# A change to a kernel

A Trainium2 kernel in raw Bass. Each change is traced through the code before it is run; then its result is given, and at the end why.

## The inputs

From the reference program:

~~~python
kernel_name = 'mk_cond_resid_d4_seqx_r2_4bebe5'
~~~

The reference program's inputs, by name, type and shape:

~~~text
x: float32 [32, 128, 2048]
cond_128: float32 [32, 128]
fside_S_0: float32 [128]
L0_cond_W0: float32 [128, 128]
L0_cond_b0: float32 [128]
L0_cond_W1: float32 [128, 128]
L0_cond_b1: float32 [128]
L0_cond_W2: float32 [128, 8]
L0_cond_b2: float32 [8]
L0_cond_weight: float32 [8, 128, 128, 1]
L0_cond_bias_k: float32 [8, 128]
L1_cond_weight: float32 [128, 32, 9]
L1_cond_c_weight: float32 [128, 128]
L2_cond_W0: float32 [128, 128]
L2_cond_b0: float32 [128]
L2_cond_W1: float32 [128, 128]
L2_cond_b1: float32 [128]
L2_cond_W2: float32 [128, 8]
L2_cond_b2: float32 [8]
L2_cond_weight: float32 [8, 128, 128, 1]
L2_cond_bias_k: float32 [8, 128]
L3_cond_W0: float32 [128, 128]
L3_cond_b0: float32 [128]
L3_cond_W1: float32 [128, 128]
L3_cond_b1: float32 [128]
L3_cond_W2: float32 [128, 8]
L3_cond_b2: float32 [8]
L3_cond_weight: float32 [8, 128, 128, 1]
L3_cond_bias_k: float32 [8, 128]
~~~

## The kernel

This version passes the check below.

~~~python
from contextlib import ExitStack
import concourse.bass as bass
from concourse import mybir
F32 = mybir.dt.float32
F32R = mybir.dt.float32r
ALU = mybir.AluOpType
ACT = mybir.ActivationFunctionType
AX_X = mybir.AxisListType.X
P = 128
B = 32
L = 2048
K = 8
PH = 4
G = 4
CG = P // G
T = L // PH
TAPS = 9
SHIFTS = 3
NL = 3
OG = 16
NOG = P // OG
EARLY_MIXES = 11
DMA = 16
PAIR = 2
UNITS = B // PAIR * PH
X_LOAD, X_SPLIT, LAYER0, X1_SPLIT, CONV, X2_SPLIT, OUTPUT, STORE = 8, 7, 6, 1, 0, -5, -6, -7
FIRST, LAST = -X_LOAD, UNITS - 1 - STORE
BODY = 8
LOOP_FROM, LOOP_TO = 2 * BODY, UNITS - BODY - 1
C_C0, C_D, C_E = 0, 4, 12
COLS = 16
N_COND, N_W0, N_B0, N_B1 = 0, B, B + NL * P, B + NL * P + NL
N_W1 = N_B1 + NL
N_W2 = N_W1 + NL * P
NET_COLS = N_W2 + NL * K
class Step:
    def __init__(self, i, r):
        self.i, self.r = i, r
        self.known = isinstance(i, int)
        self.u = BODY * i + r if self.known else None
    def has(self, lead):
        return not self.known or 0 <= self.u + lead < UNITS
    def is_first(self, lead, unit=0):
        return self.known and self.u + lead == unit
    def quarter(self, lead):
        return (self.r + lead) % PH
    def side(self, lead):
        return (self.r + lead) % 2
    def pair_side(self, lead):
        return (self.r + lead) // PH % 2
    def count(self, per, lead, extra=0):
        return self.i * (BODY * per) + (per * (self.r + lead) + extra)
    def uses(self, per, lead, extra=0):
        return self.i * (BODY // 2 * per) + (per * ((self.r + lead) // 2) + extra)
    def pairs(self, per, lead, extra=0):
        return self.i * (BODY // PH * per) + (per * ((self.r + lead) // PH) + extra)
def wait(eng, semaphore, value):
    if not isinstance(value, int) or value > 0:
        eng.wait_ge(semaphore, value)
def units_of(s, lead):
    unit = s.u + lead - (UNITS - 2 * PH) if s.known else -1
    if 0 <= unit < PH:
        late = [s.u + unit, s.u + unit + 1] if unit < PH // 2 else []
        return [Step(u // BODY, u % BODY) for u in late]
    return [s] if s.has(lead) else []
def vector_takes_x2_hi(s):
    return s.known and s.u + X2_SPLIT >= UNITS - 2 * PH
def share(s, total, first, end):
    if not s.known or not first <= s.u < end:
        return range(0)
    return range(total * (s.u - first) // (end - first), total * (s.u + 1 - first) // (end - first))
def mixes_of(s):
    return [EARLY_MIXES + n for n in share(s, NL * NOG - EARLY_MIXES, -LAYER0, -LAYER0 // 2)]
def pairs_of(s):
    return share(s, B // PAIR, -LAYER0 // 2, 0)
def run_steps(eng, body, first=FIRST):
    for u in range(first, LOOP_FROM):
        body(Step(u // BODY, u % BODY))
    with eng.Fori(LOOP_FROM // BODY, (LOOP_TO + 1) // BODY) as i:
        for r in range(BODY):
            body(Step(i, r))
    for u in range(LOOP_TO + 1, LAST + 1):
        body(Step(u // BODY, u % BODY))
def cond_resid_kernel(nc, x, net, rows, consts, mix, bias, conv, c_weight, out):
    with ExitStack() as ctx:
        def sb(name, shape, dt=F32):
            return ctx.enter_context(nc.sbuf_tensor(name, shape, dt))
        def sem(name):
            return ctx.enter_context(nc.semaphore(name))
        def two(name, shape, dt=F32):
            return [sb(f"{name}{j}", shape, dt) for j in range(2)]
        x_sb = two("x_sb", [P, PAIR, T])
        x_hi = two("x_hi", [P, PAIR, T], F32R)
        x_lo = two("x_lo", [P, PAIR, T], F32R)
        x1_chan = two("x1_chan", [P, PAIR, T])
        x1_poly = two("x1_poly", [P, G, PAIR, T])
        x1_hi = two("x1_hi", [P, PAIR, T + 2], F32R)
        x1_lo = two("x1_lo", [P, PAIR, T + 2], F32R)
        x2_poly = two("x2_poly", [P, PAIR, T])
        x2_chan = two("x2_chan", [P, PH, PAIR, T])
        x2_hi = two("x2_hi", [P, PAIR, T], F32R)
        x2_lo = two("x2_lo", [P, PAIR, T], F32R)
        y_sb = two("y_sb", [P, PAIR, T])
        a0_hi = two("a0_hi", [P, PAIR, P], F32R)
        a0_lo = two("a0_lo", [P, PAIR, P], F32R)
        m_hi = two("m_hi", [P, PAIR, P], F32R)
        m_lo = two("m_lo", [P, PAIR, P], F32R)
        cur = two("cur", [P, COLS])
        a0_all = sb("a0_all", [P, B, P])
        m_all = sb("m_all", [P, B, P])
        conv_hi = sb("conv_hi", [P, G, SHIFTS, P], F32R)
        conv_lo = sb("conv_lo", [P, G, SHIFTS, P], F32R)
        c0_all = sb("c0_all", [P, B + PAIR])
        c2_all = sb("c2_all", [P, B])
        c3_all = sb("c3_all", [P, B])
        d_all = sb("d_all", [P, B, G])
        e_all = sb("e_all", [P, B])
        consts_sb = sb("consts_sb", [P, P + OG])
        eye_sb, mask_sb = consts_sb[:, 0:P], consts_sb[:, P:P + OG]
        rows_sb = sb("rows_sb", [1, NL * K + G * P])
        b2_row, fside_row = rows_sb[:, 0:NL * K], rows_sb[:, NL * K:].rearrange("p (g m) -> p g m", g=G)
        bias_sb = sb("bias_sb", [K, NL, P])
        ones_sb = sb("ones_sb", [1, B])
        hid0 = sb("hid0", [P, NL, B])
        hid1 = sb("hid1", [P, NL, B])
        lmax = sb("lmax", [B, NL])
        lsub = sb("lsub", [B, NL, K])
        lexp = sb("lexp", [B, NL, K])
        lsum = sb("lsum", [B, NL])
        linv = sb("linv", [B, NL])
        att = sb("att", [B, NL, K, OG])
        att_hi = sb("att_hi", [P, NL, B], F32R)
        att_lo = sb("att_lo", [P, NL, B])
        att_t = sb("att_t", [K, NL, B])
        def part(buf, pattern, at, size):
            return buf[:].rearrange(pattern)[:, at:at + size]
        late = (x1_poly[1], "p g b t -> p (g b t)")
        conv_f = part(*late, 0, G * SHIFTS * P).rearrange("p (g s m) -> p g s m", g=G, s=SHIFTS)
        cw_sb = part(*late, 1536, G * P).rearrange("p (g m) -> p g m", g=G)
        def halves(hi, lo, at):
            return [b[:, at:at + B * OG].rearrange("p (b o) -> p b o", b=B) for b in (hi, lo)]
        flat = "p b t -> p (b t)"
        spare = [buf[1][:].rearrange(flat) for buf in (x1_hi, x1_lo)]
        after_a0 = [buf[0][:].rearrange(flat) for buf in (x1_hi, x1_lo)]
        spread = [halves(*spare, 0), halves(*spare, B * OG), halves(*after_a0, 0)]
        def by_og(buf):
            return part(buf, flat, 0, NOG * P).rearrange("p (g m) -> p g m", g=NOG)
        mix_f = [by_og(y_sb[0]), by_og(x2_poly[0]), by_og(x2_poly[1])]
        mix_parts = [(by_og(x1_hi[0]), by_og(x1_lo[0])), (by_og(x2_hi[0]), by_og(x2_lo[0])),
                     (by_og(x2_hi[1]), by_og(x2_lo[1]))]
        net_sb = part(y_sb[1], flat, 0, NET_COLS)
        cond_sb = net_sb[:, N_COND:N_COND + B]
        w0_sb = net_sb[:, N_W0:N_W0 + NL * P].rearrange("p (n m) -> p n m", n=NL)
        w1_sb = net_sb[:, N_W1:N_W1 + NL * P].rearrange("p (n m) -> p n m", n=NL)
        w2_sb = net_sb[:, N_W2:N_W2 + NL * K].rearrange("p (n k) -> p n k", n=NL)
        b0_sb, b1_sb = net_sb[:, N_B0:N_B0 + NL], net_sb[:, N_B1:N_B1 + NL]
        a23_all = [buf[:].rearrange("p q b t -> p (q b t)").rearrange("p (n m) -> p n m", n=B)
                   for buf in x2_chan]
        def banks(name):
            return ctx.enter_context(nc.psum_tensor(name, [P, PAIR, 512], F32))
        l0_ps = banks("l0_ps")
        cv_ps = banks("cv_ps")
        y_ps = banks("y_ps")
        mix_ps = banks("mix_ps")
        net_loaded = sem("net_loaded")
        net2_loaded = sem("net2_loaded")
        consts_loaded = sem("consts_loaded")
        mix_loaded = [sem(f"mix_loaded{n}") for n in range(NL)]
        bias_loaded = sem("bias_loaded")
        conv_loaded = sem("conv_loaded")
        x_loaded = [sem(f"x_loaded{j}") for j in range(2)]
        remap1 = [sem(f"remap1_{j}") for j in range(2)]
        remap2 = [sem(f"remap2_{j}") for j in range(2)]
        stored = [sem(f"stored{j}") for j in range(2)]
        ones_set = sem("ones_set")
        chain = sem("chain")
        pool_chain = sem("pool_chain")
        gelus = sem("gelus")
        logits_less_max = sem("logits_less_max")
        att_ready = sem("att_ready")
        att_split = sem("att_split")
        att_t_ready = sem("att_t_ready")
        spread_hi = [sem(f"spread_hi{n}") for n in range(NL)]
        spread_lo = [sem(f"spread_lo{n}") for n in range(NL)]
        mix_split = [sem(f"mix_split{n}") for n in range(NL)]
        setup_pe = sem("setup_pe")
        exp_done = sem("exp_done")
        mix_made = sem("mix_made")
        mix_out = sem("mix_out")
        bias_out = sem("bias_out")
        m_made = sem("m_made")
        m_out = sem("m_out")
        e_out = sem("e_out")
        zero_cols = sem("zero_cols")
        zero_consts = sem("zero_consts")
        conv_split = sem("conv_split")
        cur_set = sem("cur_set")
        a0_split = sem("a0_split")
        m_split = sem("m_split")
        x_hi_done = sem("x_hi_done")
        x_lo_done = sem("x_lo_done")
        l0_done = sem("l0_done")
        x1_out = sem("x1_out")
        x1_hi_done = sem("x1_hi_done")
        x1_lo_done = sem("x1_lo_done")
        conv_done = sem("conv_done")
        x2_out = sem("x2_out")
        x2_hi_done = sem("x2_hi_done")
        x2_lo_done = sem("x2_lo_done")
        y_done = sem("y_done")
        y_out = sem("y_out")
        ROWS_DMA = 4 * DMA
        prep_ps = [mix_ps[:, 0, :], mix_ps[:, 1, :], cv_ps[:, 0, :], cv_ps[:, 1, :]]
        RING = len(prep_ps)
        att_ps = [l0_ps[:, 0, 0:B], l0_ps[:, 1, 0:B], l0_ps[:, 1, B:2 * B]]
        block = ctx.enter_context(nc.Block())
        def split_x2_hi(eng, s, op, *identity):
            j, m, p = s.side(X2_SPLIT), s.pair_side(X2_SPLIT), s.quarter(X2_SPLIT)
            if p == 0:
                for h in range(2):
                    eng.wait_ge(remap2[h], s.uses(ROWS_DMA, X2_SPLIT, 2 * ROWS_DMA))
            wait(eng, y_done, s.count(2, X2_SPLIT, -2))
            op(x2_hi[j][:], x2_chan[m][:, p], *identity).then_inc(x2_hi_done, 1)
        @block.sync
        def _(sp):
            def load(s):
                wait(sp, x_lo_done, s.count(1, X_LOAD, -1))
                sp.dma_start(x_sb[s.side(X_LOAD)][:],
                             x[bass.ds(s.pairs(PAIR, X_LOAD), PAIR), :, s.quarter(X_LOAD), :].rearrange(
                                 "b c t -> c b t")).then_inc(x_loaded[s.side(X_LOAD)], DMA)
            def store(s):
                wait(sp, y_out, s.count(2, STORE, 2))
                sp.dma_start(out[bass.ds(s.pairs(PAIR, STORE), PAIR), :, s.quarter(STORE), :].rearrange(
                    "b c t -> c b t"), y_sb[s.side(STORE)][:]).then_inc(stored[s.side(STORE)], DMA)
            sp.dma_start(net_sb[:, :N_W1], net[:, :N_W1]).then_inc(net_loaded, DMA)
            sp.dma_start(net_sb[:, N_W1:], net[:, N_W1:]).then_inc(net2_loaded, DMA)
            sp.dma_start(rows_sb[:], rows).then_inc(net2_loaded, DMA)
            sp.dma_start(consts_sb[:], consts).then_inc(consts_loaded, DMA)
            sp.dma_start(cw_sb, c_weight).then_inc(bias_loaded, DMA)
            sp.dma_start(bias_sb[:], bias).then_inc(bias_loaded, DMA)
            sp.dma_start(mix_f[0], mix[:, 0]).then_inc(mix_loaded[0], DMA)
            load(Step(-1, 0))
            for n in range(1, NL):
                sp.dma_start(mix_f[n], mix[:, n]).then_inc(mix_loaded[n], DMA)
            sp.dma_start(conv_f, conv).then_inc(conv_loaded, DMA)
            def step(s):
                if s.has(X_LOAD):
                    load(s)
                if s.has(LAYER0):
                    q, j = s.quarter(LAYER0), s.side(LAYER0)
                    wait(sp, x1_out, s.count(2, LAYER0, 2))
                    for g in range(G):
                        sp.dma_start(x1_poly[s.pair_side(LAYER0)][CG * q:CG * (q + 1), g],
                                     x1_chan[j][CG * g:CG * (g + 1)]).then_inc(remap1[j], DMA)
                for t in units_of(s, STORE):
                    store(t)
                if s.has(CONV):
                    g, j = s.quarter(CONV), s.side(CONV)
                    wait(sp, x2_out, s.count(2, CONV, 2))
                    for p in range(PH):
                        sp.dma_start(x2_chan[s.pair_side(CONV)][CG * g:CG * (g + 1), p],
                                     x2_poly[j][CG * p:CG * (p + 1)]).then_inc(remap2[j], DMA)
            run_steps(sp, step, FIRST + 1)
            for j in range(2):
                sp.wait_ge(stored[j], DMA * (UNITS // 2))
        @block.tensor
        def _(pe):
            pe.wait_ge(net_loaded, DMA)
            for n in range(NL):
                pe.matmul(y_ps[:, 0, B * n:B * (n + 1)], w0_sb[:, n, :], cond_sb, start=True,
                          stop=True).then_inc(setup_pe, 1)
            pe.wait_ge(net2_loaded, 2 * DMA)
            for n in range(NL):
                pe.wait_ge(gelus, n + 1)
                pe.matmul(y_ps[:, 1, B * n:B * (n + 1)], w1_sb[:, n, :], hid0[:, n, :], start=True,
                          stop=True).then_inc(setup_pe, 1)
            logits = y_ps[0:B, 0, 128:128 + NL * K]
            pe.wait_ge(ones_set, 1)
            pe.matmul(logits, ones_sb[:], b2_row, start=True, stop=False, skip_group_check=True)
            for n in range(NL):
                pe.wait_ge(gelus, NL + n + 1)
                mm = pe.matmul(logits[:, K * n:K * (n + 1)], hid1[:, n, :], w2_sb[:, n, :], start=False, stop=True,
                               skip_group_check=True)
            mm.then_inc(setup_pe, 1)
            pe.wait_ge(bias_loaded, 2 * DMA)
            for g in range(G):
                pe.matmul(y_ps[:, 1, 128 + B * g:128 + B * (g + 1)], cw_sb[:, g, :], cond_sb, start=True,
                          stop=False)
                pe.matmul(y_ps[:, 1, 128 + B * g:128 + B * (g + 1)], fside_row[:, g, :], ones_sb[:],
                          start=False, stop=True)
            pe.wait_ge(consts_loaded, DMA)
            for n in range(NL):
                pe.wait_ge(att_ready, 1 if n == 0 else 2)
                pe.matmul(att_ps[n], att[:, n].rearrange("b k o -> b (k o)"), eye_sb[0:B, 0:B], start=True,
                          stop=True).then_inc(setup_pe, 1)
            for n in range(NL):
                mm = pe.matmul(l0_ps[0:K, 1, 128 + B * n:128 + B * (n + 1)], att[:, n, :, 0], eye_sb[0:B, 0:B],
                               start=True, stop=True)
            mm.then_inc(setup_pe, 1)
            def mixture(n):
                layer, o = n // NOG, n % NOG
                if o == 0:
                    pe.wait_ge(mix_split[layer], 2)
                    pe.wait_ge(spread_hi[layer], 1)
                wait(pe, mix_out, n + 1 - RING)
                (w_hi, w_lo), (a_hi, a_lo) = mix_parts[layer], spread[layer]
                for k, (w, a) in enumerate(((w_hi, a_hi), (w_lo, a_hi), (w_hi, a_lo))):
                    if o == 0 and k == 2:
                        pe.wait_ge(spread_lo[layer], 1)
                    mm = pe.matmul(prep_ps[n % RING], w[:, o, :], a.rearrange("p b o -> p (b o)"), start=(k == 0),
                                   stop=(k == 2))
                mm.then_inc(mix_made, 1)
            def pair_product(m):
                if m == 0:
                    pe.wait_ge(mix_out, NL * NOG)
                    pe.wait_ge(bias_out, 4)
                wait(pe, m_out, m + 1 - RING)
                wait(pe, e_out, m + 1 - RING)
                ps = prep_ps[m % RING]
                for k in range(PAIR):
                    n = PAIR * m + k
                    pe.matmul(ps[:, P * k:P * (k + 1)], a23_all[0][:, n, :], a23_all[1][:, n, :],
                              start=True, stop=True)
                    mm = pe.matmul(ps[:, PAIR * P + k:PAIR * P + k + 1], a23_all[1][:, n, :], c2_all[:, n:n + 1],
                                   start=True, stop=True)
                mm.then_inc(m_made, 1)
            for n in range(NOG):
                mixture(n)
            pe.wait_ge(att_t_ready, 1)
            for n in range(NL):
                mm = pe.matmul(y_ps[:, 0, 256 + B * n:256 + B * (n + 1)], bias_sb[:, n, :], att_t[:, n, :],
                               start=True, stop=True)
            mm.then_inc(setup_pe, 1)
            for n in range(NOG, EARLY_MIXES):
                mixture(n)
            def layer0(s):
                pe.wait_ge(x_lo_done, s.count(1, LAYER0, 1))
                if s.quarter(LAYER0) == 0:
                    pe.wait_ge(a0_split, s.pairs(2, LAYER0, 2))
                if s.is_first(LAYER0):
                    pe.wait_ge(att_split, 4)
                    pe.wait_ge(att_t_ready, 1)
                j, m = s.side(LAYER0), s.pair_side(LAYER0)
                for k in range(PAIR):
                    wait(pe, x1_out, s.count(2, LAYER0, k - 1))
                    for n, (w, a) in enumerate(((a0_hi, x_hi), (a0_lo, x_hi), (a0_hi, x_lo))):
                        mm = pe.matmul(l0_ps[:, k, 0:T], w[m][:, k, :], a[j][:, k, :], start=(n == 0), stop=(n == 2))
                    mm.then_inc(l0_done, 1)
            def convolve(s):
                pe.wait_ge(x1_lo_done, s.count(1, CONV, 1))
                if s.is_first(CONV):
                    pe.wait_ge(conv_split, 2)
                    pe.wait_ge(zero_cols, 4)
                    pe.wait_ge(m_out, B // PAIR)
                    pe.wait_ge(e_out, B // PAIR)
                j, g = s.side(CONV), s.quarter(CONV)
                for k in range(PAIR):
                    wait(pe, x2_out, s.count(2, CONV, k - 1))
                    n = 0
                    for sh in range(SHIFTS):
                        for w, a in ((conv_hi, x1_hi), (conv_lo, x1_hi), (conv_hi, x1_lo)):
                            mm = pe.matmul(cv_ps[:, k, 0:T], w[:, g, sh, :], a[j][:, k, sh:sh + T],
                                           start=(n == 0), stop=(n == 3 * SHIFTS - 1))
                            n += 1
                    mm.then_inc(conv_done, 1)
            def output(s):
                pe.wait_ge(x2_lo_done, s.count(1, OUTPUT, 1))
                if s.quarter(OUTPUT) == 0:
                    pe.wait_ge(m_split, s.pairs(2, OUTPUT, 2))
                j, m = s.side(OUTPUT), s.pair_side(OUTPUT)
                for k in range(PAIR):
                    wait(pe, y_out, s.count(2, OUTPUT, k - 1))
                    for n, (w, a) in enumerate(((m_hi, x2_hi), (m_lo, x2_hi), (m_hi, x2_lo))):
                        mm = pe.matmul(y_ps[:, k, 0:T], w[m][:, k, :], a[j][:, k, :], start=(n == 0), stop=(n == 2))
                    mm.then_inc(y_done, 1)
            def step(s):
                if s.has(LAYER0):
                    layer0(s)
                if s.has(CONV):
                    convolve(s)
                for t in units_of(s, OUTPUT):
                    output(t)
                for n in mixes_of(s):
                    mixture(n)
                for m in pairs_of(s):
                    pair_product(m)
            run_steps(pe, step)
        @block.scalar
        def _(act):
            for layer, (bias, to) in enumerate(((b0_sb, hid0), (b1_sb, hid1))):
                act.wait_ge(setup_pe, NL * (layer + 1))
                for n in range(NL):
                    nc.scalar.activation(to[:, n, :], y_ps[:, layer, B * n:B * (n + 1)], ACT.Gelu,
                                         bias=bias[:, n:n + 1]).then_inc(gelus, 1)
            act.wait_ge(logits_less_max, 1)
            nc.scalar.activation(lexp[:], lsub[:], ACT.Exp).then_inc(exp_done, 1)
            for n in range(1, NL):
                act.wait_ge(mix_loaded[n], DMA)
                nc.scalar.activation(mix_parts[n][0], mix_f[n], ACT.Identity).then_inc(mix_split[n], 1)
            def evacuate_y(s):
                c = cur[s.pair_side(0)]
                j = s.side(OUTPUT)
                wait(act, stored[j], s.uses(DMA, OUTPUT))
                for k in range(PAIR):
                    act.wait_ge(y_done, s.count(2, OUTPUT, k + 1))
                    col = C_E + PAIR * (((s.r % PH) + OUTPUT) // PH + 2) + k
                    nc.scalar.activation(y_sb[j][:, k, :], y_ps[:, k, 0:T], ACT.Identity,
                                         bias=c[:, col:col + 1]).then_inc(y_out, 1)
            def step(s):
                c = cur[s.pair_side(0)]
                if s.r % PH == 0 or s.is_first(LAYER0):
                    act.wait_ge(cur_set, s.pairs(3, 0, 3 * 3))
                if s.has(LAYER0):
                    j = s.side(LAYER0)
                    wait(act, remap1[j], s.uses(ROWS_DMA, LAYER0))
                    if s.quarter(LAYER0) == 0:
                        wait(act, x1_lo_done, s.count(1, LAYER0, -PH))
                    if s.is_first(LAYER0, PH):
                        act.wait_ge(conv_split, 2)
                        act.wait_ge(mix_made, NL * NOG)
                    for k in range(PAIR):
                        act.wait_ge(l0_done, s.count(2, LAYER0, k + 1))
                        col = C_C0 + PAIR * (((s.r % PH) + LAYER0) // PH - 1) + k
                        nc.scalar.activation(x1_chan[j][:, k, :], l0_ps[:, k, 0:T], ACT.Identity,
                                             bias=c[:, col:col + 1]).then_inc(x1_out, 1)
                if s.has(X2_SPLIT) and not vector_takes_x2_hi(s):
                    split_x2_hi(act, s, nc.scalar.activation, ACT.Identity)
                if s.has(CONV):
                    j = s.side(CONV)
                    wait(act, remap2[j], s.uses(ROWS_DMA, CONV))
                    if s.quarter(CONV) == 0:
                        wait(act, x2_lo_done, s.count(1, CONV, -PH))
                    if s.is_first(CONV):
                        act.wait_ge(m_made, B // PAIR)
                    for k in range(PAIR):
                        act.wait_ge(conv_done, s.count(2, CONV, k + 1))
                        col = C_D + G * k + s.quarter(CONV)
                        nc.scalar.activation(x2_poly[j][:, k, :], cv_ps[:, k, 0:T], ACT.Identity,
                                             bias=c[:, col:col + 1]).then_inc(x2_out, 1)
                for t in units_of(s, OUTPUT):
                    if t.u != s.u:
                        act.wait_ge(cur_set, t.pairs(3, 0, 3 * 3))
                    evacuate_y(t)
                for m in pairs_of(s):
                    act.wait_ge(m_made, m + 1)
                    nc.scalar.activation(m_all[:, PAIR * m:PAIR * (m + 1), :].rearrange("p n m -> p (n m)"),
                                         prep_ps[m % RING][:, 0:PAIR * P], ACT.Identity).then_inc(m_out, 1)
            run_steps(act, step)
        @block.gpsimd
        def _(pool):
            nc.gpsimd.memset(ones_sb[:], 1.0).then_inc(ones_set, 1)
            for j in range(2):
                nc.gpsimd.memset(cur[j][:], 0.0).then_inc(zero_consts, 1)
            nc.gpsimd.memset(c0_all[:, B:], 0.0).then_inc(zero_consts, 1)
            def spread_part(layer, half):
                src = (att_hi[:].bitcast(F32), att_lo[:])[half][:, layer, :]
                nc.gpsimd.tensor_tensor(spread[layer][half], src.unsqueeze(2).to_broadcast([P, B, OG]),
                                        mask_sb.unsqueeze(1).to_broadcast([P, B, OG]),
                                        ALU.mult).then_inc((spread_hi, spread_lo)[half][layer], 1)
            pool.wait_ge(consts_loaded, DMA)
            pool.wait_ge(att_split, 2)
            spread_part(0, 1)
            pool.wait_ge(att_split, 4)
            for n in range(1, NL):
                if n == NL - 1:
                    pool.wait_ge(mix_made, NOG)
                spread_part(n, 0)
                spread_part(n, 1)
                pool.wait_ge(mix_loaded[n], DMA)
                pool.wait_ge(mix_split[n], 1)
                nc.gpsimd.tensor_tensor(mix_parts[n][1], mix_f[n], mix_parts[n][0].bitcast(F32),
                                        ALU.subtract).then_inc(mix_split[n], 1)
            pool.wait_ge(zero_consts, 3)
            pool.wait_ge(bias_out, 4)
            def set_cur(s):
                to = cur[s.pair_side(0)]
                base = s.pairs(PAIR, 0)
                for table, col, ahead, width, per in ((c0_all, C_C0, PAIR, 2 * PAIR, 1), (d_all, C_D, 0, PAIR, G),
                                                      (e_all, C_E, -2 * PAIR, 2 * PAIR, 1)):
                    lo, hi = 0, width
                    if s.known:
                        lo, hi = max(0, -(base + ahead)), min(width, B - (base + ahead))
                    if lo >= hi:
                        nc.gpsimd.memset(to[:, col:col + 1], 0.0).then_inc(cur_set, 1)
                        continue
                    src = table[:, bass.ds(base + (ahead + lo), hi - lo)]
                    dst = to[:, col + per * lo:col + per * hi]
                    if per > 1:
                        dst = dst.rearrange("p (n g) -> p n g", g=per)
                    nc.gpsimd.tensor_copy(dst, src).then_inc(cur_set, 1)
            def step(s):
                if s.is_first(X_SPLIT):
                    pool.wait_ge(conv_loaded, DMA)
                    nc.gpsimd.tensor_tensor(conv_f[:, :, 1, :], conv_f[:, :, 1, :],
                                            eye_sb.unsqueeze(1).to_broadcast([P, G, P]), ALU.add).then_inc(pool_chain, 1)
                    pool.wait_ge(pool_chain, 1)
                    nc.gpsimd.tensor_copy(conv_hi[:], conv_f).then_inc(conv_split, 1)
                    pool.wait_ge(conv_split, 1)
                    nc.gpsimd.tensor_tensor(conv_lo[:], conv_f, conv_hi[:].bitcast(F32),
                                            ALU.subtract).then_inc(conv_split, 1)
                    pool.wait_ge(mix_made, NL * NOG)
                    for j in range(2):
                        for buf in (x1_hi[j], x1_lo[j]):
                            nc.gpsimd.memset(buf[:, :, 0:T + 2:T + 1].bitcast(F32), 0.0).then_inc(zero_cols, 1)
                if s.r % PH:
                    return
                ahead = Step(s.i, s.r + PH) if not s.known else Step((s.u + PH) // BODY, (s.u + PH) % BODY)
                if s.known and s.u + PH > LAST:
                    return
                if s.is_first(0):
                    pool.wait_ge(e_out, B // PAIR)
                if not s.known:
                    pool.wait_ge(x1_out, s.count(2, LAYER0, 0))
                    pool.wait_ge(x2_out, s.count(2, CONV, 0))
                    pool.wait_ge(y_out, s.count(2, OUTPUT, 0))
                else:
                    for done, lead in ((x1_out, LAYER0), (x2_out, CONV), (y_out, OUTPUT)):
                        wait(pool, done, 2 * min(s.u + lead, UNITS))
                set_cur(ahead)
            set_cur(Step(-1, 0))
            run_steps(pool, step, -BODY)
        @block.vector
        def _(dve):
            steps = [0]
            def after(ins):
                steps[0] += 1
                ins.then_inc(chain, 1)
                dve.wait_ge(chain, steps[0])
            def mix_evacuate(n):
                layer, o = n // NOG, n % NOG
                to = a0_all if layer == 0 else a23_all[layer - 1]
                dve.wait_ge(mix_made, n + 1)
                nc.vector.tensor_tensor(to[:, :, OG * o:OG * (o + 1)],
                                        prep_ps[n % RING].rearrange("p (b o) -> p b o", b=B),
                                        eye_sb[:, OG * o:OG * (o + 1)].unsqueeze(1).to_broadcast([P, B, OG]),
                                        ALU.add).then_inc(mix_out, 1)
            def split_x(s):
                j = s.side(X_SPLIT)
                dve.wait_ge(x_loaded[j], s.uses(DMA, X_SPLIT, DMA))
                wait(dve, l0_done, s.count(2, X_SPLIT, -2))
                nc.vector.tensor_copy(x_hi[j][:], x_sb[j][:]).then_inc(x_hi_done, 1)
                dve.wait_ge(x_hi_done, s.count(1, X_SPLIT, 1))
                nc.vector.tensor_tensor(x_lo[j][:], x_sb[j][:], x_hi[j][:].bitcast(F32),
                                        ALU.subtract).then_inc(x_lo_done, 1)
            def split_weights(s, lead, every, hi, lo, done, reader):
                m = s.pair_side(lead)
                src = every[:, bass.ds(s.pairs(PAIR, lead), PAIR), :]
                wait(dve, reader, s.count(2, lead, -2 * PH))
                nc.vector.tensor_scalar(hi[m][:], src, 1.0, None, ALU.mult).then_inc(done, 1)
                dve.wait_ge(done, s.pairs(2, lead, 1))
                nc.vector.tensor_tensor(lo[m][:], src, hi[m][:].bitcast(F32), ALU.subtract).then_inc(done, 1)
            def split_x2_lo(s):
                j, m, p = s.side(X2_SPLIT), s.pair_side(X2_SPLIT), s.quarter(X2_SPLIT)
                if p == 0:
                    if s.is_first(X2_SPLIT):
                        dve.wait_ge(m_out, B // PAIR)
                    split_weights(s, X2_SPLIT, m_all, m_hi, m_lo, m_split, y_done)
                    for h in range(2):
                        dve.wait_ge(remap2[h], s.uses(ROWS_DMA, X2_SPLIT, 2 * ROWS_DMA))
                if vector_takes_x2_hi(s):
                    split_x2_hi(dve, s, nc.vector.tensor_copy)
                dve.wait_ge(x2_hi_done, s.count(1, X2_SPLIT, 1))
                wait(dve, y_done, s.count(2, X2_SPLIT, -2))
                nc.vector.tensor_tensor(x2_lo[j][:], x2_chan[m][:, p], x2_hi[j][:].bitcast(F32),
                                        ALU.subtract).then_inc(x2_lo_done, 1)
            def step(s):
                if s.has(X1_SPLIT):
                    j, m, g = s.side(X1_SPLIT), s.pair_side(X1_SPLIT), s.quarter(X1_SPLIT)
                    if g == 0:
                        for h in range(2):
                            dve.wait_ge(remap1[h], s.uses(ROWS_DMA, X1_SPLIT, 2 * ROWS_DMA))
                    wait(dve, conv_done, s.count(2, X1_SPLIT, -2))
                    nc.vector.tensor_copy(x1_hi[j][:, :, 1:T + 1], x1_poly[m][:, g]).then_inc(x1_hi_done, 1)
                    dve.wait_ge(x1_hi_done, s.count(1, X1_SPLIT, 1))
                    nc.vector.tensor_tensor(x1_lo[j][:, :, 1:T + 1], x1_poly[m][:, g],
                                            x1_hi[j][:, :, 1:T + 1].bitcast(F32), ALU.subtract).then_inc(x1_lo_done, 1)
                if s.has(X_SPLIT) and not s.is_first(X_SPLIT):
                    split_x(s)
                    if s.quarter(X_SPLIT) == 0:
                        split_weights(s, X_SPLIT, a0_all, a0_hi, a0_lo, a0_split, l0_done)
                for t in units_of(s, X2_SPLIT):
                    split_x2_lo(t)
                for n in mixes_of(s):
                    mix_evacuate(n)
                for m in pairs_of(s):
                    dve.wait_ge(m_out, m + 1)
                    nc.vector.tensor_tensor(e_all[:, PAIR * m:PAIR * (m + 1)],
                                            prep_ps[m % RING][:, PAIR * P:PAIR * (P + 1)],
                                            c3_all[:, PAIR * m:PAIR * (m + 1)], ALU.add).then_inc(e_out, 1)
            dve.wait_ge(mix_loaded[0], DMA)
            nc.vector.tensor_copy(mix_parts[0][0], mix_f[0]).then_inc(mix_split[0], 1)
            dve.wait_ge(mix_split[0], 1)
            nc.vector.tensor_tensor(mix_parts[0][1], mix_f[0], mix_parts[0][0].bitcast(F32),
                                    ALU.subtract).then_inc(mix_split[0], 1)
            dve.wait_ge(setup_pe, 2 * NL + 1)
            logits = y_ps[0:B, 0, 128:128 + NL * K].rearrange("b (n k) -> b n k", n=NL)
            after(nc.vector.tensor_reduce(lmax[:], logits, AX_X, ALU.max))
            nc.vector.tensor_tensor(lsub[:], logits, lmax[:].unsqueeze(2).to_broadcast([B, NL, K]),
                                    ALU.subtract).then_inc(logits_less_max, 1)
            dve.wait_ge(exp_done, 1)
            after(nc.vector.tensor_reduce(lsum[:], lexp[:], AX_X, ALU.add))
            after(nc.vector.reciprocal(linv[:], lsum[:]))
            for part_of in (slice(0, 1), slice(1, NL)):
                size = part_of.stop - part_of.start
                nc.vector.tensor_tensor(att[:, part_of],
                                        lexp[:, part_of].unsqueeze(3).to_broadcast([B, size, K, OG]),
                                        linv[:, part_of].unsqueeze(2).unsqueeze(3).to_broadcast([B, size, K, OG]),
                                        ALU.mult).then_inc(att_ready, 1)
            def split_att(src, part_of, done):
                nc.vector.tensor_copy(att_hi[:, part_of], src).then_inc(att_split, 1)
                dve.wait_ge(att_split, done + 1)
                nc.vector.tensor_tensor(att_lo[:, part_of], src, att_hi[:, part_of].bitcast(F32),
                                        ALU.subtract).then_inc(att_split, 1)
            dve.wait_ge(consts_loaded, DMA)
            dve.wait_ge(setup_pe, 2 * NL + 2)
            split_att(att_ps[0], 0, 0)
            nc.vector.tensor_tensor(spread[0][0], att_hi[:, 0, :].bitcast(F32).unsqueeze(2).to_broadcast([P, B, OG]),
                                    mask_sb.unsqueeze(1).to_broadcast([P, B, OG]), ALU.mult).then_inc(spread_hi[0], 1)
            dve.wait_ge(setup_pe, 2 * NL + 5)
            split_att(l0_ps[:, 1, 0:2 * B].rearrange("p (n b) -> p n b", b=B), slice(1, NL), 2)
            nc.vector.tensor_copy(att_t[:], l0_ps[0:K, 1, 128:128 + NL * B].rearrange("k (n b) -> k n b",
                                                                                      n=NL)).then_inc(att_t_ready, 1)
            split_x(Step(-1, BODY - X_SPLIT))
            for n in range(NOG):
                mix_evacuate(n)
            dve.wait_ge(mix_out, NOG)
            split_weights(Step(-1, BODY - X_SPLIT), X_SPLIT, a0_all, a0_hi, a0_lo, a0_split, l0_done)
            dve.wait_ge(setup_pe, 2 * NL + 6)
            for n, to in enumerate((c0_all, c2_all, c3_all)):
                nc.vector.tensor_copy(to[:, 0:B], y_ps[:, 0, 256 + B * n:256 + B * (n + 1)]).then_inc(bias_out, 1)
            nc.vector.tensor_copy(d_all[:].rearrange("p n g -> p g n"),
                                  y_ps[:, 1, 128:128 + G * B].rearrange("p (g n) -> p g n", g=G)).then_inc(bias_out, 1)
            for n in range(NOG, EARLY_MIXES):
                mix_evacuate(n)
            run_steps(dve, step, -X_SPLIT)
_INS = ["x", "net", "rows", "consts", "mix", "bias", "conv", "c_weight"]
def kernel(**inputs):
    import numpy as np
    import concourse.bacc as bacc
    from concourse.bass_utils import run_bass_kernel_spmd
    a = {n: np.asarray(v) for n, v in inputs.items()}
    layers = ("L0", "L2", "L3")
    def stack(name, axis):
        return np.stack([a[f"{n}_cond_{name}"] for n in layers], axis=axis)
    taps = a["L1_cond_weight"].reshape(G, CG, CG, TAPS)
    conv = np.zeros((PH, CG, G, SHIFTS, PH, CG), np.float32)
    for s in range(SHIFTS):
        for q in range(PH):
            for p in range(PH):
                k = PH * (s - 1) + q - p + TAPS // 2
                if 0 <= k < TAPS:
                    conv[q, :, :, s, p, :] = taps[:, :, :, k].transpose(2, 0, 1)
    def by_phase(m):
        m = m.reshape(m.shape[0], G, 1, CG)
        return np.broadcast_to(m, (m.shape[0], G, PH, CG)).reshape(m.shape[0], G, P)
    def by_columns(m):
        return m.reshape(K, NOG, OG, P).transpose(0, 2, 1, 3).reshape(K * OG, NOG, P)
    w = [a[f"{n}_cond_weight"][..., 0] for n in layers]
    laid = {
        "x": a["x"].reshape(B, P, T, PH).transpose(0, 1, 3, 2),
        "net": np.concatenate([a["cond_128"].T, stack("W0", 1).reshape(P, NL * P), stack("b0", 1), stack("b1", 1),
                               stack("W1", 1).reshape(P, NL * P), stack("W2", 1).reshape(P, NL * K)], axis=1),
        "rows": np.concatenate([stack("b2", 0).reshape(1, NL * K), by_phase(a["fside_S_0"].reshape(1, P)).reshape(1, -1)],
                               axis=1),
        "consts": np.concatenate([np.eye(P, dtype=np.float32), np.tile(np.eye(OG, dtype=np.float32), (K, 1))],
                                 axis=1),
        "mix": np.stack([by_columns(w[0]), by_columns(w[1].transpose(0, 2, 1)), by_columns(w[2])], axis=1),
        "bias": stack("bias_k", 1),
        "conv": conv.reshape(P, G, SHIFTS, P),
        "c_weight": by_phase(a["L1_cond_c_weight"].T),
    }
    nc = bacc.Bacc("TRN2", target_bir_lowering=False, num_devices=1)
    arrays, args = {}, []
    for name in _INS:
        v = np.ascontiguousarray(laid[name])
        arrays[f"in_{name}_dram"] = v
        args.append(nc.dram_tensor(f"in_{name}_dram", v.shape, mybir.dt.from_np(v.dtype), kind="ExternalInput").ap())
    args.append(nc.dram_tensor("out_dram", (B, P, PH, T), F32, kind="ExternalOutput").ap())
    cond_resid_kernel(nc, *args)
    got = run_bass_kernel_spmd(nc, [arrays], core_ids=[0]).results[0]["out_dram"]
    return np.ascontiguousarray(got.transpose(0, 1, 3, 2)).reshape(B, P, L)
~~~

## The check

Each version is built for the chip and then run in the instruction-level simulator with its race detector on. The run must end, and the outputs must be finite and agree with the reference within bounds. A version can fail by a data race, a semaphore race, a deadlock, NaN or inf, wrong values, a read of memory that it has not written, or a refusal by the build. The simulator fills memory that was never written with NaN and refuses most reads of bytes that still belong to an earlier tile.

## Change 1, to the kernel above

~~~diff
--- before.py
+++ after.py
@@ -64,7 +64,13 @@
         return [Step(u // BODY, u % BODY) for u in late]
     return [s] if s.has(lead) else []
 def vector_takes_x2_hi(s):
-    return s.known and s.u + X2_SPLIT >= UNITS - 2 * PH
+    return s.known and UNITS - 2 * PH <= s.u + X2_SPLIT <= UNITS - PH
+def scalar_takes_x_hi(s):
+    return s.known and s.u < -LAYER0 // 2
+def has_spare(s, lead):
+    return s.known and s.u + lead >= UNITS - 2
+def of_unit(s, lead, buffers, spares):
+    return (spares if has_spare(s, lead) else buffers)[s.side(lead)]
 def share(s, total, first, end):
     if not s.known or not first <= s.u < end:
         return range(0)
@@ -171,6 +177,7 @@
         x_loaded = [sem(f"x_loaded{j}") for j in range(2)]
         remap1 = [sem(f"remap1_{j}") for j in range(2)]
         remap2 = [sem(f"remap2_{j}") for j in range(2)]
+        last_rows = [sem(f"last_rows{p}") for p in range(PH)]
         stored = [sem(f"stored{j}") for j in range(2)]
         ones_set = sem("ones_set")
         chain = sem("chain")
@@ -214,13 +221,23 @@
         RING = len(prep_ps)
         att_ps = [l0_ps[:, 0, 0:B], l0_ps[:, 1, 0:B], l0_ps[:, 1, B:2 * B]]
         block = ctx.enter_context(nc.Block())
-        def split_x2_hi(eng, s, op, *identity):
-            j, m, p = s.side(X2_SPLIT), s.pair_side(X2_SPLIT), s.quarter(X2_SPLIT)
-            if p == 0:
+        x2_hi_end = [buf[:, :, 0:T] for buf in x1_hi]
+        x2_lo_end = [buf[:, :, 0:T] for buf in x1_lo]
+        def rows_back(eng, s):
+            p = s.quarter(X2_SPLIT)
+            if s.known and s.u + X2_SPLIT >= UNITS - PH:
+                eng.wait_ge(remap2[0], ROWS_DMA * (UNITS // 2))
+                eng.wait_ge(remap2[1], ROWS_DMA * (UNITS // 2 - 1))
+                eng.wait_ge(last_rows[p], DMA)
+            elif p == 0:
                 for h in range(2):
                     eng.wait_ge(remap2[h], s.uses(ROWS_DMA, X2_SPLIT, 2 * ROWS_DMA))
-            wait(eng, y_done, s.count(2, X2_SPLIT, -2))
-            op(x2_hi[j][:], x2_chan[m][:, p], *identity).then_inc(x2_hi_done, 1)
+        def split_x2_hi(eng, s, op, *identity):
+            rows_back(eng, s)
+            to = of_unit(s, X2_SPLIT, x2_hi, x2_hi_end)
+            if not has_spare(s, X2_SPLIT):
+                wait(eng, y_done, s.count(2, X2_SPLIT, -2))
+            op(to[:], x2_chan[s.pair_side(X2_SPLIT)][:, s.quarter(X2_SPLIT)], *identity).then_inc(x2_hi_done, 1)
         @block.sync
         def _(sp):
             def load(s):
@@ -231,7 +248,7 @@
             def store(s):
                 wait(sp, y_out, s.count(2, STORE, 2))
                 sp.dma_start(out[bass.ds(s.pairs(PAIR, STORE), PAIR), :, s.quarter(STORE), :].rearrange(
-                    "b c t -> c b t"), y_sb[s.side(STORE)][:]).then_inc(stored[s.side(STORE)], DMA)
+                    "b c t -> c b t"), of_unit(s, STORE, y_sb, x_sb)[:]).then_inc(stored[s.side(STORE)], DMA)
             sp.dma_start(net_sb[:, :N_W1], net[:, :N_W1]).then_inc(net_loaded, DMA)
             sp.dma_start(net_sb[:, N_W1:], net[:, N_W1:]).then_inc(net2_loaded, DMA)
             sp.dma_start(rows_sb[:], rows).then_inc(net2_loaded, DMA)
@@ -259,7 +276,8 @@
                     wait(sp, x2_out, s.count(2, CONV, 2))
                     for p in range(PH):
                         sp.dma_start(x2_chan[s.pair_side(CONV)][CG * g:CG * (g + 1), p],
-                                     x2_poly[j][CG * p:CG * (p + 1)]).then_inc(remap2[j], DMA)
+                                     x2_poly[j][CG * p:CG * (p + 1)]).then_inc(
+                                         last_rows[p] if s.is_first(CONV, UNITS - 1) else remap2[j], DMA)
             run_steps(sp, step, FIRST + 1)
             for j in range(2):
                 sp.wait_ge(stored[j], DMA * (UNITS // 2))
@@ -364,14 +382,15 @@
                             n += 1
                     mm.then_inc(conv_done, 1)
             def output(s):
+                hi, lo = of_unit(s, OUTPUT, x2_hi, x2_hi_end), of_unit(s, OUTPUT, x2_lo, x2_lo_end)
                 pe.wait_ge(x2_lo_done, s.count(1, OUTPUT, 1))
                 if s.quarter(OUTPUT) == 0:
                     pe.wait_ge(m_split, s.pairs(2, OUTPUT, 2))
-                j, m = s.side(OUTPUT), s.pair_side(OUTPUT)
+                m = s.pair_side(OUTPUT)
                 for k in range(PAIR):
                     wait(pe, y_out, s.count(2, OUTPUT, k - 1))
-                    for n, (w, a) in enumerate(((m_hi, x2_hi), (m_lo, x2_hi), (m_hi, x2_lo))):
-                        mm = pe.matmul(y_ps[:, k, 0:T], w[m][:, k, :], a[j][:, k, :], start=(n == 0), stop=(n == 2))
+                    for n, (w, a) in enumerate(((m_hi, hi), (m_lo, hi), (m_hi, lo))):
+                        mm = pe.matmul(y_ps[:, k, 0:T], w[m][:, k, :], a[:, k, :], start=(n == 0), stop=(n == 2))
                     mm.then_inc(y_done, 1)
             def step(s):
                 if s.has(LAYER0):
@@ -394,20 +413,29 @@
                                          bias=bias[:, n:n + 1]).then_inc(gelus, 1)
             act.wait_ge(logits_less_max, 1)
             nc.scalar.activation(lexp[:], lsub[:], ACT.Exp).then_inc(exp_done, 1)
+            def split_x_hi(s):
+                j = s.side(X_SPLIT)
+                act.wait_ge(x_loaded[j], s.uses(DMA, X_SPLIT, DMA))
+                wait(act, l0_done, s.count(2, X_SPLIT, -2))
+                nc.scalar.activation(x_hi[j][:], x_sb[j][:], ACT.Identity).then_inc(x_hi_done, 1)
+            split_x_hi(Step(-1, BODY - X_SPLIT))
             for n in range(1, NL):
                 act.wait_ge(mix_loaded[n], DMA)
                 nc.scalar.activation(mix_parts[n][0], mix_f[n], ACT.Identity).then_inc(mix_split[n], 1)
             def evacuate_y(s):
                 c = cur[s.pair_side(0)]
-                j = s.side(OUTPUT)
-                wait(act, stored[j], s.uses(DMA, OUTPUT))
+                y = of_unit(s, OUTPUT, y_sb, x_sb)
+                if not has_spare(s, OUTPUT):
+                    wait(act, stored[s.side(OUTPUT)], s.uses(DMA, OUTPUT))
                 for k in range(PAIR):
                     act.wait_ge(y_done, s.count(2, OUTPUT, k + 1))
                     col = C_E + PAIR * (((s.r % PH) + OUTPUT) // PH + 2) + k
-                    nc.scalar.activation(y_sb[j][:, k, :], y_ps[:, k, 0:T], ACT.Identity,
+                    nc.scalar.activation(y[:, k, :], y_ps[:, k, 0:T], ACT.Identity,
                                          bias=c[:, col:col + 1]).then_inc(y_out, 1)
             def step(s):
                 c = cur[s.pair_side(0)]
+                if scalar_takes_x_hi(s) and s.has(X_SPLIT) and not s.is_first(X_SPLIT):
+                    split_x_hi(s)
                 if s.r % PH == 0 or s.is_first(LAYER0):
                     act.wait_ge(cur_set, s.pairs(3, 0, 3 * 3))
                 if s.has(LAYER0):
@@ -423,7 +451,10 @@
                         col = C_C0 + PAIR * (((s.r % PH) + LAYER0) // PH - 1) + k
                         nc.scalar.activation(x1_chan[j][:, k, :], l0_ps[:, k, 0:T], ACT.Identity,
                                              bias=c[:, col:col + 1]).then_inc(x1_out, 1)
-                if s.has(X2_SPLIT) and not vector_takes_x2_hi(s):
+                if s.is_first(X2_SPLIT, UNITS - PH):
+                    for u in range(s.u + 1, s.u + PH):
+                        split_x2_hi(act, Step(u // BODY, u % BODY), nc.scalar.activation, ACT.Identity)
+                elif s.has(X2_SPLIT) and not vector_takes_x2_hi(s) and not (s.known and s.u > UNITS - PH - X2_SPLIT):
                     split_x2_hi(act, s, nc.scalar.activation, ACT.Identity)
                 if s.has(CONV):
                     j = s.side(CONV)
@@ -538,7 +569,8 @@
                 j = s.side(X_SPLIT)
                 dve.wait_ge(x_loaded[j], s.uses(DMA, X_SPLIT, DMA))
                 wait(dve, l0_done, s.count(2, X_SPLIT, -2))
-                nc.vector.tensor_copy(x_hi[j][:], x_sb[j][:]).then_inc(x_hi_done, 1)
+                if not scalar_takes_x_hi(s):
+                    nc.vector.tensor_copy(x_hi[j][:], x_sb[j][:]).then_inc(x_hi_done, 1)
                 dve.wait_ge(x_hi_done, s.count(1, X_SPLIT, 1))
                 nc.vector.tensor_tensor(x_lo[j][:], x_sb[j][:], x_hi[j][:].bitcast(F32),
                                         ALU.subtract).then_inc(x_lo_done, 1)
@@ -550,18 +582,19 @@
                 dve.wait_ge(done, s.pairs(2, lead, 1))
                 nc.vector.tensor_tensor(lo[m][:], src, hi[m][:].bitcast(F32), ALU.subtract).then_inc(done, 1)
             def split_x2_lo(s):
-                j, m, p = s.side(X2_SPLIT), s.pair_side(X2_SPLIT), s.quarter(X2_SPLIT)
+                m, p = s.pair_side(X2_SPLIT), s.quarter(X2_SPLIT)
                 if p == 0:
                     if s.is_first(X2_SPLIT):
                         dve.wait_ge(m_out, B // PAIR)
                     split_weights(s, X2_SPLIT, m_all, m_hi, m_lo, m_split, y_done)
-                    for h in range(2):
-                        dve.wait_ge(remap2[h], s.uses(ROWS_DMA, X2_SPLIT, 2 * ROWS_DMA))
+                rows_back(dve, s)
+                hi, lo = of_unit(s, X2_SPLIT, x2_hi, x2_hi_end), of_unit(s, X2_SPLIT, x2_lo, x2_lo_end)
                 if vector_takes_x2_hi(s):
                     split_x2_hi(dve, s, nc.vector.tensor_copy)
                 dve.wait_ge(x2_hi_done, s.count(1, X2_SPLIT, 1))
-                wait(dve, y_done, s.count(2, X2_SPLIT, -2))
-                nc.vector.tensor_tensor(x2_lo[j][:], x2_chan[m][:, p], x2_hi[j][:].bitcast(F32),
+                if not has_spare(s, X2_SPLIT):
+                    wait(dve, y_done, s.count(2, X2_SPLIT, -2))
+                nc.vector.tensor_tensor(lo[:], x2_chan[m][:, p], hi[:].bitcast(F32),
                                         ALU.subtract).then_inc(x2_lo_done, 1)
             def step(s):
                 if s.has(X1_SPLIT):
~~~

### Trace

1. The diff in order.
 - `vector_takes_x2_hi` narrows to a unit range. New helpers are `scalar_takes_x_hi`, `has_spare` and `of_unit`.
 - `last_rows[0..3]` are four new semaphores.
 - `x2_hi_end`/`x2_lo_end` are views of `x1_hi`/`x1_lo`. `rows_back` holds the remap waits, and `split_x2_hi` uses both.
 - `store` and `evacuate_y` may use `x_sb` in place of `y_sb`.
 - The last `CONV` unit's remaps increment `last_rows[p]`.
 - PE `output` picks its operands by unit.
 - ACT gains `split_x_hi` (`x_hi`, `x_hi_done`) and a batch of `split_x2_hi` at one step.
 - DVE `split_x` skips its copy for some units. `split_x2_lo` uses `rows_back` and the spares.

2. Constants: UNITS = 16·4 = 64, the loop covers u = 16..55, and LAST = 70. `-LAYER0 // 2` is -3, so `scalar_takes_x_hi` holds for u = -7..-4, which is x units 0..3. `has_spare` holds for units 62 and 63. The vector takes x2 units 56..60.

3. Does `x_hi_done` mix two incrementers? ACT does unit 0 from the prologue, then units 1, 2 and 3 at steps -6, -5 and -4. DVE waits for 1, 2, 3 and 4 in turn before each `x_lo`, and makes its own copy only from unit 4. DVE therefore holds ACT's fourth increment before adding a fifth, so each wait has one meaning.
 Overwriting `x_hi[0]` for unit 2 waits `l0_done` >= 2·2-2 = 2. That is PE done with unit 0, and PE itself waited `x_lo_done` >= 1, which covers DVE's read of it. Unit 3 waits for 4.

4. Can ACT block at the start? Unit 0's x load is issued before mix 1 and 2, with no positive wait. At step -5 ACT waits `l0_done` >= 2. PE runs `layer0(0)` at step -6, and its `x1_out` waits there are not positive. `x_sb[0]` is reloaded for unit 2 only after `x_lo_done` >= 1, which follows the hi copy. No cycle appears.

5. Remaps. Side 1 units 1, 3, ..., 61 give 31 increments of 64 on `remap2[1]`, which is 1984 = `ROWS_DMA * (UNITS // 2 - 1)`. Side 0 gives 2048. Unit 63 goes to `last_rows[p]`, 16 each. ACT at CONV unit 63 waits `remap2[1]` >= 64·31 = 1984, which is reachable. The final counts agree with the constants.

6. Spare `x1_hi`/`x1_lo` for units 62 and 63: is PE still convolving from them? `last_rows[p]` is raised by a DMA that SP issues after `x2_out` >= 128. That follows `conv_done` >= 128, so all readers of both x1 sides have finished. The writes of x1, including Pool's zero columns, precede convolution through `x1_lo_done` and `zero_cols`. The view `[:, :, 0:T]` of a T+2 buffer is in bounds, and its matmul slice has 512 columns. `rows_back` is called on both ACT and DVE, so both spare writes are covered.

7. Spare `x_sb` for y units 62 and 63: the last x load is unit 63, whose `x_lo_done` precedes layer 0 and hence everything that leads to `y_done`. The store waits `y_out` and reads the same `x_sb` side. `stored[j]` still reaches 16·32.

8. Which steps run the late x2 units? `units_of` puts 56 and 57 at their first step, u = 61, and 58 and 59 at u = 62. Unit 60 runs at u = 65, 61 at 66, 62 at 67 and 63 at 68 on DVE. On ACT, `s.is_first(X2_SPLIT, UNITS - PH)` holds at u = 65, and the loop there splits u = 66, 67 and 68, which is units 61, 62 and 63. The `elif` excludes u > 65, so nothing is done twice. Every unit has one writer.

9. Can ACT stall at u = 65? Unit 61 waits `y_done` >= 2·61-2 = 120, meaning units 0..59. PE's outputs 58 and 59 run at step 63, and ACT evacuates both at step 63, before step 65. That wait can be met, so the batch does not deadlock. Unit 60's evacuation at step 66 comes later, and nothing in the batch needs it.

10. Does the batch share `x2_hi_done` safely with DVE's unit 60? DVE at u = 65 executes `op(to[:], ...).then_inc(x2_hi_done, 1)` for unit 60. It then runs `dve.wait_ge(x2_hi_done, s.count(1, X2_SPLIT, 1))`, that is >= 61, and then reads `x2_hi[0]` in the subtract. The count before is 60. ACT's unit 61 adds to the same semaphore.
 ACT's gates are `remap2[0]` >= 2048, `remap2[1]` >= 1984, `last_rows[1]` >= 16 and `y_done` >= 120. DVE's unit 60 needs the same remap values, `last_rows[0]`, and `y_done` >= 118. None of ACT's gates depends on unit 60's copy, and `y_done` 120 stops at unit 59.

11. Concretely, with the count at 60, ACT's unit 61 may finish first and raise it to 61. DVE's wait for its own copy then passes on the wrong increment, and the subtract reads `x2_hi[0]` while the copy may still be writing. The Trainium skill's VectorE page says the pipeline drain does not make a same-engine read-after-write safe, so queue order does not cover this.
 The next wait, >= 62 for unit 61, can likewise be met by different sets among units 60 to 63. In the earlier version DVE made units 56..63 itself, each followed by its own wait, so the order was single. At the handover from unit 55 (ACT) to 56 (DVE), DVE has first waited for 56 increments, which closes that one. At 60/61 no such line exists.

12. Could `cur_set` or another ACT wait imply unit 60's copy? At u = 64 ACT waits `cur_set` >= 57. Pool sets that at step 60 from `y_out` for units before 54. It says nothing about unit 60.

13. Weighing: the x prologue, the spare buffers and the last remaps close. The fault is the unordered pair of increments on `x2_hi_done` from DVE (unit 60) and ACT (61..63) against the wait for 61. The ambiguity stands in the code on any schedule. The stale read of `x2_hi[0]` is its consequence only when ACT gets ahead. The forecast is a semaphore race, with a data race on `x2_hi[0]` as the second reading.

Verdict before the run: it fails with a semaphore race (chance of passing: 8 in 100).

### Result

The version failed with a semaphore race.

~~~text
SemaphoreRace: DVE (I-3930) waits for semaphore $159 x2_hi_done >= 61, which can be met by DVE (I-3928) (incremented it to 61) and also by Activation (I-3016) (incremented it to 62): on hardware the wait may pass after either.
~~~

## Trying a fix

Steps 10 and 11 found this fault: the wait for `x2_hi_done` >= 61 belongs to DVE's unit 60, and the increment to 62 is Activation's from its batch of units 61 to 63. Activation needs a wait for unit 60's increment at the top of that batch.

~~~diff
--- before.py
+++ after.py
@@ -453,4 +453,5 @@
                                              bias=c[:, col:col + 1]).then_inc(x1_out, 1)
                 if s.is_first(X2_SPLIT, UNITS - PH):
+                    act.wait_ge(x2_hi_done, s.count(1, X2_SPLIT, 1))
                     for u in range(s.u + 1, s.u + PH):
                         split_x2_hi(act, Step(u // BODY, u % BODY), nc.scalar.activation, ACT.Identity)
~~~

At step 65 `s.count(1, X2_SPLIT, 1)` is 61, so Activation adds 62 to 64 only after DVE's copy of unit 60, the increment that DVE's own wait counts. The risk is a deadlock, but that copy needs only the last remaps, `m_out`, and `y_done` up to 118, all supplied without the batch. Activation has evacuated unit 59 by step 63. A race hidden in the spare buffers remains possible, though their chains recount cleanly. Chance of passing: 92 in 100.

The patched version passed the check.

The run confirms the added wait for 61 in the simulator, with no deadlock; the patched version was not run on a chip. It cures the fault and gives up the overlap of Activation's copy of unit 61 with DVE's copy of unit 60. The forecast's "needs only" is too narrow: before that copy `split_weights` also waits `m_split` >= 31, and the `m_out` wait stands at unit 0, not at unit 60.

## Why change 1 failed

The rule behind the message is this: an increment that a `>=` wait did not count, but that could meet it in place of a counted one, has to be ordered after that wait, or after the increments that it counted. Before the change DVE's own next wait protected these lines, since no ACT increment followed unit 55's.

A chip could be harmed: if ACT increments first, DVE's subtract may read `x2_hi[0]` before its own copy lands, and the Trainium skill's VectorE page says the drain does not make a same-engine read-after-write safe.

The trace in hindsight. The forecast was right. Steps 10 and 11 decided it, and they hold. The pass of the patched version, in the simulator, supports steps 3 to 9 on the `x_hi` prologue, the remap counts, the spare buffers and the ACT batch. The second reading in step 13, a data race on `x2_hi[0]`, was not reported; the patched version does not have it, since the wait for 61 can then be met only by DVE's own copy.

To carry over. When a change lets one engine run ahead on units whose completion shares a semaphore with another engine's units, check at each handover that the other engine's next increment is ordered after the wait that does not count it, or after the increments which that wait counts.
